# A change to a kernel

A Trainium2 kernel in Tile. Each change is traced through the code before it is run; then its result is given, and at the end why.

## The reference

~~~python
import numpy as np
import jax
import jax.numpy as jnp
def _softmax(x, axis=-1):
    return jax.nn.softmax(x, axis=axis)
def _gelu(x):
    return jax.nn.gelu(x, approximate=True)
def _silu(x):
    return jax.nn.silu(x)
def _sigmoid(x):
    return jax.nn.sigmoid(x)
def _layernorm(x, axis=-1, eps=1e-05):
    m = jnp.mean(x, axis=axis, keepdims=True)
    v = jnp.var(x, axis=axis, keepdims=True)
    return (x - m) / jnp.sqrt(v + eps)
def _scatter_add(tgt, idx, src, axis=0):
    return tgt.at[idx].add(src)
def _segment_sum(src, seg, n):
    return jax.ops.segment_sum(src, seg, n)
kernel_name = 'mk_cond_resid_d1_seqx_r4_8c6c49'
def setup_inputs(seed: int=0):
    np.random.seed(seed)
    _w = jnp.asarray
    def _rec_inputs():
        import jax
        import jax.numpy as jnp
        _rk = jax.random.key(seed)
        x = -0.0002928 + 1 * jax.random.normal(jax.random.fold_in(_rk, 1), (64, 64, 256), jnp.float32)
        _lenS = 64 - jax.random.randint(jax.random.fold_in(_rk, 7), (64,), 0, max(1, 64 // 4) + 1, jnp.int32)
        _lenS2 = 64 - jax.random.randint(jax.random.fold_in(_rk, 8), (64,), 0, max(1, 64 // 4) + 1, jnp.int32)
        cond_256 = -0.106481 + 1.03144 * jax.random.normal(jax.random.fold_in(_rk, 11), (64, 64), jnp.float32)
        return (x, cond_256)
    x, cond_256 = _rec_inputs()
    def _L0_cond_setup():
        import jax, jax.numpy as jnp
        import numpy as np
        TOP_K = 2
        EPS = 1e-06
        B, S, H, G, E, M = (2, 512, 256, 64, 8, 512)
        key = jax.random.key(seed)
        ks = jax.random.split(key, 16)
        s_h = 1.0 / np.sqrt(H)
        s_g = 1.0 / np.sqrt(G)
        s_m = 1.0 / np.sqrt(M)
        return {'x': jax.random.normal(ks[0], (B, S, H), jnp.float32), 'genre_embed': jax.random.normal(ks[1], (B, 1, G), jnp.float32), 'rms_w': jnp.ones((H,), jnp.float32), 'wg_W': jax.random.normal(ks[2], (H, E), jnp.float32) * s_h, 'wg_b': jnp.zeros((E,), jnp.float32), 'gg_W': jax.random.normal(ks[3], (G, E), jnp.float32) * s_g, 'gg_b': jnp.zeros((E,), jnp.float32), 'W1': jax.random.normal(ks[4], (E, H, M), jnp.float32) * s_h, 'b1': jnp.zeros((E, M), jnp.float32), 'W2': jax.random.normal(ks[5], (E, M, M), jnp.float32) * s_m, 'b2': jnp.zeros((E, M), jnp.float32), 'W3': jax.random.normal(ks[6], (E, M, H), jnp.float32) * s_m, 'b3': jnp.zeros((E, H), jnp.float32)}
    _L0_cond_all = _L0_cond_setup()
    _L0_cond_in = {k: v for k, v in _L0_cond_all.items() if k in ('rms_w', 'wg_W', 'wg_b', 'gg_W', 'gg_b', 'W1', 'b1', 'W2', 'b2', 'W3', 'b3')}
    del _L0_cond_all
    return {'x': x, 'cond_256': cond_256, 'L0_cond_rms_w': _L0_cond_in['rms_w'], 'L0_cond_wg_W': _L0_cond_in['wg_W'], 'L0_cond_wg_b': _L0_cond_in['wg_b'], 'L0_cond_gg_W': _L0_cond_in['gg_W'], 'L0_cond_gg_b': _L0_cond_in['gg_b'], 'L0_cond_W1': _L0_cond_in['W1'], 'L0_cond_b1': _L0_cond_in['b1'], 'L0_cond_W2': _L0_cond_in['W2'], 'L0_cond_b2': _L0_cond_in['b2'], 'L0_cond_W3': _L0_cond_in['W3'], 'L0_cond_b3': _L0_cond_in['b3']}
def reference(x, cond_256, L0_cond_rms_w, L0_cond_wg_W, L0_cond_wg_b, L0_cond_gg_W, L0_cond_gg_b, L0_cond_W1, L0_cond_b1, L0_cond_W2, L0_cond_b2, L0_cond_W3, L0_cond_b3):
    import jax
    import jax.numpy as jnp
    def _L0_cond_ref(x, genre_embed, rms_w, wg_W, wg_b, gg_W, gg_b, W1, b1, W2, b2, W3, b3):
        import jax, jax.numpy as jnp
        import numpy as np
        TOP_K = 2
        EPS = 1e-06
        E = W1.shape[0]
        var = jnp.mean(x * x, axis=-1, keepdims=True)
        xn = rms_w * (x * jax.lax.rsqrt(var + EPS))
        gate = xn @ wg_W + wg_b + (genre_embed @ gg_W + gg_b)
        gate_w = jax.nn.softmax(gate, axis=-1)
        topk_w, topk_i = jax.lax.top_k(gate_w, TOP_K)
        cw = jnp.sum(jax.nn.one_hot(topk_i, E, dtype=x.dtype) * topk_w[..., None], axis=-2)
        h1 = jax.nn.relu(jnp.einsum('bsh,ehm->bsem', x, W1) + b1)
        h2 = jax.nn.relu(jnp.einsum('bsem,emn->bsen', h1, W2) + b2)
        out_e = jnp.einsum('bsen,enh->bseh', h2, W3) + b3
        return jnp.einsum('bseh,bse->bsh', out_e, cw)
    x = x + _L0_cond_ref(x, cond_256[:, None, :], L0_cond_rms_w, L0_cond_wg_W, L0_cond_wg_b, L0_cond_gg_W, L0_cond_gg_b, L0_cond_W1, L0_cond_b1, L0_cond_W2, L0_cond_b2, L0_cond_W3, L0_cond_b3)
    return x
_drawn_inputs = setup_inputs
def setup_inputs(seed=0):
    import zlib
    import numpy as np
    out = dict(_drawn_inputs(seed))
    spreads = {'L0_cond_rms_w': (1.0, 0.2),
     'L0_cond_wg_b': (0.0, 0.1),
     'L0_cond_gg_b': (0.0, 0.1),
     'L0_cond_b1': (0.0, 0.32),
     'L0_cond_b2': (0.0, 0.1),
     'L0_cond_b3': (0.0, 0.1)}
    factors = {}
    for name, (base, spread) in spreads.items():
        noise = np.random.default_rng([zlib.crc32(name.encode()), seed]).standard_normal(out[name].shape)
        drawn = base * np.exp(spread * noise) if base else spread * noise
        out[name] = jnp.asarray(drawn.astype(out[name].dtype))
    for name, factor in factors.items():
        out[name] = (out[name] * factor).astype(out[name].dtype)
    return out
~~~

## The kernel

This version passes the check below. Parts that the changes do not touch are left out, as marked.

~~~python
from contextlib import ExitStack
import numpy as np
import concourse.bass as bass
import concourse.tile as tile
from concourse import mybir
from concourse.bass import ts
from concourse.masks import make_identity
from concourse._compat import with_exitstack
F32 = mybir.dt.float32
F16 = mybir.dt.float16
F32R = mybir.dt.float32r
I32 = mybir.dt.int32
# ... lines 13 to 15 left out
EPS = 1e-6
# ... lines 17 to 77 left out
):
    nc = tc.nc
    V = nc.vector
    P = 128
    B, S, H = x.shape
    G = cond.shape[1]
    E, _, M = W1.shape
    NT = B * S
    NI = NT // P
    TPB = 4
    NG = NI // TPB
    HC = H // P
    MC = M // P
    REP = P // B
    TOPK = 2
    NA = 8
    GA = NA // TPB
    NB = NI - NA
# ... lines 96 to 101 left out
    HALF = 2
    EXS = range(1, E, 3)
    SEL = slice(EXS.start, EXS.stop, EXS.step)
    FE = len(EXS)
    F = HALF * FE
    MID = BT - 0.5
    NREST = (NPAIR - max(FE - E + TOPK, 0) * BT + E * (BT - 1)) // BT
# ... lines 109 to 112 left out
    GC = 16
    NCH = TOPK * NI // GC
    xrows = x.rearrange("b s h -> (b s) h")
    orows = out.rearrange("b s h -> (b s) h")
    xr = xrows.rearrange("(p i) h -> p i h", p=P)
# ... lines 118 to 120 left out
    const = ctx.enter_context(tc.tile_pool(name="const", bufs=1))
    wall = ctx.enter_context(tc.tile_pool(name="wall", bufs=1))
    psum = ctx.enter_context(tc.tile_pool(name="psum", bufs=1, space=bass.MemoryType.PSUM))
    PB = [psum.tile([P, 512], F32, tag=f"pb{k}", name=f"pb{k}") for k in range(8)]
    def buf(pool, shape, name, dt=F32):
        return pool.tile(shape, dt, tag=name, name=name)
    rings = {}
    def ring(pool, shape, tag, bufs, b, dt=F32):
        if tag not in rings:
            rings[tag] = [buf(pool, shape, f"{tag}_{k}", dt) for k in range(bufs)]
        return rings[tag][b % bufs]
    rwT = const.tile([P, HC], F32, name="rwT")
    wg_in = const.tile([P, HC, E], F32, name="wg_in")
    cond_sb = const.tile([B, G], F32, name="cond_sb")
    gg_sb = const.tile([G + 2, E], F32, name="gg_sb")
    b3_sb = const.tile([P, E, H], F32, name="b3_sb")
    w1r = [wall.tile([P, HC, M], F32, name=f"w1r{k}") for k in range(RING)]
    w2r = [wall.tile([P, MC, M], F32, name=f"w2r{k}") for k in range(RING)]
    w3r = [wall.tile([P, MC, H], F32, name=f"w3r{k}") for k in range(RING)]
    front = ExitStack()
    head = front.enter_context(tc.tile_pool(name="head", bufs=1, side="right", reuse_waits="tile"))
    xTh = head.tile([P, 4, TPB * P], F32, name="xTh")
    big = head.tile([P, NG - GA, TPB, H], F32, name="big")
# ... lines 144 to 148 left out
    ident = const.tile([P, P], F32, name="ident")
    make_identity(nc, ident)
    nc.gpsimd.dma_start(cond_sb, cond)
    nc.gpsimd.dma_start(gg_sb[G : G + 1, :], gg_b.unsqueeze(0))
    nc.gpsimd.dma_start(gg_sb[G + 1 : G + 2, :], wg_b.unsqueeze(0))
    one = const.tile([P, 1], F32, name="one")
    V.memset(one, 1.0)
    onesr, tri, ntri = (head.tile([P, P], F32R, name=a) for a in ("ones", "tri", "ntri"))
    V.tensor_copy(onesr, one.to_broadcast([P, P]))
    ones = onesr.bitcast(F32)
# ... lines 159 to 161 left out
    neg = const.tile([P, 1], F32, name="neg")
    V.memset(neg, -1.0)
    nc.gpsimd.affine_select(
        out=ntri, in_=neg.to_broadcast([P, P]), pattern=[[1, P]], compare_op=ALU.is_ge, fill=0.0, base=0, channel_multiplier=-1
    )
    both = head.tile([P, P // 2], F32, name="both")
    nc.gpsimd.tensor_tensor(both, ident[:, 0 : P // 2], ident[:, P // 2 : P], ALU.add)
# ... lines 169 to 176 left out
    iot = const.tile([P, 1], F32, name="iot")
    nc.gpsimd.iota(iot, [[0, 1]], base=0, channel_multiplier=1, allow_small_or_imprecise_dtypes=True)
    eidx = const.tile([P, E], F32, name="eidx")
    nc.gpsimd.iota(eidx, [[1, E]], base=0, channel_multiplier=0, allow_small_or_imprecise_dtypes=True)
    tidx = const.tile([P, NREST], F32, name="tidx")
    tile16 = const.tile([P, NREST], F16, name="tile16")
# ... lines 183 to 187 left out
        nc.inline_tensor(np.array(known, np.float32), name="shapes").ap(),
    )
    OFFA = NT // 2 - 4
    assert OFFA % NI >= NA
    toka = const.tile([P, NA], F32, name="toka")
    nc.gpsimd.iota(toka, [[1, NA]], base=-OFFA, channel_multiplier=NI, allow_small_or_imprecise_dtypes=True)
    tokc = const.tile([P, NI], F32, name="tokc")
    nc.gpsimd.iota(tokc, [[1, NI]], base=1, channel_multiplier=NI, allow_small_or_imprecise_dtypes=True)
    tokv = const.tile([P, NI], F32, name="tokv")
    nc.gpsimd.tensor_scalar(tokv, tokc, float(NT // 2), float(-NT - 1), ALU.is_gt, ALU.mult)
    tok16 = const.tile([P, NI], F16, name="tok16")
# ... lines 199 to 205 stand in the diff
    vT = const.tile([P, 2, E, MC], F32, name="vT")
    xin = [big[:, j % (NG - GA)] for j in range(NG)]
    def load_x(j, n=1):
        k = j % (NG - GA)
        nc.sync.dma_start(
            big[:, k : k + n], xr[:, j * TPB : (j + n) * TPB, :].rearrange("p (j k) h -> p j k h", j=n)
        )
    gx = head
    def t2(name, n, dt=F32):
        return buf(gx, [P, n], name, dt)
    def t3(name, n):
# ... lines 217 to 219 left out
    cw8B = t3("cw8B", NI)
    warm, ggate = te("warm"), te("ggate")
    wg_sb = buf(gx, [P, HC, 32], "wg_sb")
    condT = buf(gx, [G + 2, B, REP], "condT")
    ss = t2("ss", NI)
    graw = t3("graw", NI)
    gTf = buf(wall, [P, SLOTS * H], "gTs")
    gTs = gTf[:, 0 : TPB * P]
    sqs = {"A": buf(gx, [P, H], "sqA", F16), "V": buf(gx, [P, H], "sqV", F16)}
    TB = [PB[k] for k in (0, 1, 2, 5, 4, 6)]
    def squares(i, eng):
        xi = xin[i // TPB][:, i % TPB, :]
        if eng == "A":
            nc.scalar.activation(sqs[eng], xi, AF.Square, accum_out=ss[:, i : i + 1])
        else:
            V.tensor_tensor_reduce(sqs[eng], xi, xi, 1.0, 0.0, ALU.mult, ALU.add, ss[:, i : i + 1])
# ... lines 236 to 243 stand in the diff
            return xTh[:, n]
        return bigf[:, 2 * TPB * H + (n - 4) * TPB * P :][:, 0 : TPB * P]
    def turn_copy(n, eng, bank):
        tp, xTc = TB[bank], turned(n)
        if eng == "V":
            V.tensor_copy(xTc, tp)
        else:
            nc.scalar.copy(xTc, tp)
    def gates(c, bufs):
        for q, n in enumerate(bufs):
            nc.tensor.matmul(
                PB[3][32 * q : 32 * q + 32, :],
# ... lines 256 to 260 left out
    def gates_2(bufs, bank):
        for q, ns in enumerate(bufs):
            for c, n in enumerate(ns):
                r = 32 * (2 * c + q)
                nc.tensor.matmul(bank[r : r + 32, :], lhsT=wg_sb[:, c, :], rhs=turned(n), start=True, stop=True)
    def upright_2(dst):
        gtp = dst[:, 0 : TPB * P // 2].rearrange("p (k r) -> p k r", k=TPB)
        for k in range(TPB):
            nc.tensor.matmul(gtp[:, k], lhsT=gTs[:, ts(k, P)], rhs=both, start=True, stop=True)
        return gtp.rearrange("p k (q e) -> p q k e", q=2)[:, :, :, 0:E]
    def upright():
        gtp = PB[7].rearrange("p (k r) -> p k r", k=TPB)
        for k in range(TPB):
            nc.tensor.transpose(gtp[:, k], gTs[:, ts(k, P)], ident)
        return gtp.rearrange("p k (q e) -> p q k e", q=TPB)[:, :, :, 0:E]
# ... lines 276 to 284 stand in the diff
            n = self.n
            self.t = {a: t2(f"{a}{z}", n) for a in ("var", "y", "t", "rstd", "den", "d2")}
            self.gate, self.w = t3(f"gate{z}", n), t3(f"w{z}", n)
            self.oh, self.pr = (buf(gx, [P, TOPK, n * E], f"{a}{z}") for a in ("oh", "pr"))
            self.ohe = self.oh.rearrange("p k (e i) -> p k e i", e=E)
            self.pre = self.pr.rearrange("p k (e i) -> p k e i", e=E)
            self.slot = self.gate.rearrange("p i e -> p (i e)").rearrange("p (e i) -> p e i", e=E)
            self.incr = buf(gx, [P, 1 + E * n], f"inc{z}", F32R)
            self.inc = self.incr.bitcast(F32)
            V.tensor_copy(self.incr[:, 0:1], fresh[:, 0, 1:2])
            self.off = PB[6 if z == "A" else 7][:, 448 : 448 + 2 * E + 1]
            self.adj, self.tot = self.off[:, 0:E], self.off[:, E : 2 * E + 1]
            self.cw8 = cw8B[:, i0:i1, :] if z == "B" else t3("cw8A", n)
            same = gTs[:, 0 : n * (E + 1)] if z == "B" else t2("same", n * (E + 1))
            self.same = same.rearrange("p (i e) -> p i e", i=n)
            if z == "A":
                V.memset(same, 0.0)
        def over_e(self, t):
            return t.unsqueeze(2).to_broadcast([P, self.n, E])
        def over_i(self, t):
# ... lines 305 to 340 stand in the diff
            ms = []
            for k, (g, top) in enumerate(zip((gf, left), tops)):
                V.tensor_tensor_scan(
                    top, fresh[:, 0 : self.n].rearrange("p i e -> p (i e)"), g, 0.0, ALU.add, ALU.max
                )
                top = top.rearrange("p (i e) -> p i e", e=E)
                m = top[:, :, E - 1]
                ms.append(m)
                yield
                if k == 0:
                    nc.gpsimd.tensor_tensor(self.w, gate, self.over_e(m), ALU.subtract)
                V.tensor_tensor(self.same[:, :, 1:], top, self.over_e(m), ALU.is_equal)
                yield
                oh = self.ohe[:, k].rearrange("p e i -> p i e")
                V.tensor_tensor(oh, self.same[:, :, 1:], self.same[:, :, 0:E], ALU.subtract)
                yield
                if k == 0:
                    V.scalar_tensor_tensor(
                        left.rearrange("p (i e) -> p i e", e=E), oh, -BIG, gate, ALU.mult, ALU.add
# ... lines 360 to 366 stand in the diff
            nc.tensor.matmul(self.adj, lhsT=ntri, rhs=at[:, 0:E], start=False, stop=True)
        def totals(self):
            at = self.incr[:, 0 : 1 + E * self.n : self.n]
            nc.tensor.matmul(self.tot, lhsT=ones, rhs=at.bitcast(F32), start=True, stop=True)
        def pick(self, dst, es=slice(0, E)):
            n = len(range(E)[es])
            V.tensor_tensor(
                self.pre[:, :, 0:n],
                self.slot[:, es].unsqueeze(1).to_broadcast([P, TOPK, n, self.n]),
                self.ohe[:, :, es],
                ALU.mult,
# ... lines 378 to 390 stand in the diff
            nc.gpsimd.tensor_tensor(self.cw8, by_token[0], self.over_e(self.t["den"]), ALU.mult)
            nc.gpsimd.tensor_tensor(self.w, by_token[1], self.over_e(self.t["d2"]), ALU.mult)
            nc.gpsimd.tensor_tensor(self.cw8, self.cw8, self.w, ALU.add)
            nc.gpsimd.dma_start(cwd.rearrange("(p i) e -> p i e", p=P)[:, i0 : i0 + cw8.shape[1], :], cw8)
    pA, pB = Part("A", 0, NA), Part("B", NA, NI)
    lo16A = t2("lo16A", GC, F16)
    mv1A = buf(gx, [P, GC, FE], "mv1A", F16)
    mvA = buf(gx, [P, GC, F], "mvA", F16)
    mvAh = mvA.rearrange("p g (e h) -> p g e h", h=HALF)
    second, lowA = t2("second", GC, F16), t2("lowA", GC, F16)
    totA1 = t2("totA1", E + 1)
    sa = t2("sa", NREST)
    fills, loads, fetches = [], [], []
    def load_weights(q, parts=(0, 1, 2)):
        e = EXS[q]
        for k in parts:
            dst, src = (
                (w1r[q], W1[e].rearrange("(p c) m -> p c m", c=HC)),
                (w2r[q], W2[e].rearrange("(c p) n -> p c n", p=P)),
# ... lines 410 to 416 stand in the diff
            squares(left.pop(0), "V")
    def first_part():
        rw2 = gTs[0:HC, 0:P]
        load_x(0)
        nc.scalar.dma_start(wg_in, wg_W.rearrange("(c p) e -> p c e", p=P))
        load_x(1)
        nc.scalar.dma_start(rw2, rms_w.rearrange("(c p) -> c p", c=HC))
        load_x(2, 2)
        nc.scalar.dma_start(gg_sb[0:G, :], gg_W)
        load_x(4, 2)
        nc.scalar.sqrt(warm, ones[:, 0:E])
# ... lines 428 to 445 stand in the diff
        for c in range(HC):
            V.tensor_scalar(wg_sb[:, c, 0:E], wg_in[:, c, :], rwT[:, c : c + 1], None, ALU.mult)
        turn_copy(0, "V", 0)
        turn(0, 1, 1, "A", 1)
        turn(1, 0, 2, "V", 2)
# ... lines 451 to 473 stand in the diff
        row_numbers(1)
        turn_pe(GA, 1, 0)
        next(chosen)
# ... lines 477 to 502 stand in the diff
        pA.pick(lo16A.rearrange("p (k i) -> p k i", k=TOPK), SEL)
        V.tensor_tensor(lowA, lo16A, lo16A, ALU.mult)
        side = lo16A.unsqueeze(2).to_broadcast([P, GC, FE])
        V.scalar_tensor_tensor(mvAh[:, :, :, 0], side, 0.0, mv1A, ALU.is_lt, ALU.mult)
        nc.gpsimd.tensor_scalar(second, lo16A, 0.0, None, ALU.is_gt)
        nc.gpsimd.tensor_tensor(mvAh[:, :, :, 1], mv1A, second.unsqueeze(2).to_broadcast([P, GC, FE]), ALU.mult)
        tabA = PB[7][:, 0:F]
        GH = GC // 4
        for g0 in range(0, GC, GH):
            hs = slice(g0, g0 + GH)
            V.tensor_tensor(
                ohA[:, :, hs], iotx[:, :, hs], lowA[:, hs].unsqueeze(1).to_broadcast([P, P, GH]), ALU.is_equal
# ... lines 515 to 522 stand in the diff
    def other_loads():
        tick = nc.gpsimd.tensor_copy(t2("tick", 1), iot)
        load_weights(0, (2,))
        load_weights(1, (0,))
        tc.add_manual_dep(
            loads[2].ins,
            tick.ins.name,
            mybir.DependencyInfo(mybir.DependencyClass.Sync, mybir.DependencyReason.DATA),
            reason="the first two tiles' rows go first",
        )
        nc.sync.dma_start(b3_sb[:, 0:2], b3[0:2].unsqueeze(0).to_broadcast([P, 2, H]))
        load_weights(1, (1, 2))
        fills.append(nc.sync.dma_start(our[:, 0:NA, :], xr[:, 0:NA, :]))
        load_weights(2)
        nc.sync.dma_start(b3_sb[:, 2:E], b3[2:E].unsqueeze(0).to_broadcast([P, E - 2, H]))
        for k in range(NF):
            fill(k)
    def second_part():
        for t in xgR:
            nc.gpsimd.memset(t[:, SLOTS - 1], 0.0)
        nc.gpsimd.tensor_copy(
            swap.rearrange("p (b k) -> p b k", k=NQ), ident.rearrange("p (k b) -> p b k", b=SQ)
# ... lines 545 to 566 stand in the diff
            graw[:, NA + 4 * TPB : NI, :].rearrange("p (q k) e -> p q k e", q=2), upright_2(PB[6])
        )
    mms = []
    def table(n=TOPK * NI):
        while mms and mms[0][2] < n:
            lo, hi, g = mms.pop(0)
            nc.tensor.matmul(PB[7][:, 0:NREST], lhsT=lo, rhs=hi, start=(g == 0), stop=(g == TOPK * NI - 1))
    def token_numbers(half):
# ... lines 575 to 581 stand in the diff
        yield
        token_numbers(1)
        more, low = te("more"), buf(gx, [P, FE, NA], "low")
        V.tensor_tensor(more, totA1[:, 1:], totA1[:, 0:E], ALU.subtract)
        V.tensor_scalar(more[:, SEL], more[:, SEL], float(-HALF * BT), 0.0, ALU.add, ALU.max)
        V.tensor_scalar(
            low, pA.slot[:, SEL], HALF * BT - MID, float(-4 * NPAIR - HALF * BT), ALU.is_lt, ALU.mult
        )
        yield
        pB.ranks()
        pB.totals()
# ... lines 593 to 595 left out
        nb_i, hf_i = te("nb_i", I32), te("hf_i", I32)
# ... lines 597 to 600 left out
        sl = buf(gx, [P, TOPK, NI], "sl")
        def across(t):
            return t.unsqueeze(1).to_broadcast([P, E, E])
        def down(t):
            return t.unsqueeze(2).to_broadcast([P, E, E])
        V.tensor_tensor(mm, more, pB.tot[:, 1:], ALU.add)
        V.tensor_tensor(mm, mm, pB.tot[:, 0:E], ALU.subtract)
        V.tensor_scalar(nb_i, mm, float(BT - 1), None, ALU.add)
        V.scalar_tensor_tensor(key, mm, float(E), eidx, ALU.mult, ALU.subtract)
        V.tensor_scalar(nb_i, nb_i, BT.bit_length() - 1, None, ALU.arith_shift_right)
        V.tensor_tensor(cmp, across(key), down(key), ALU.is_gt)
        V.tensor_copy(nbf, nb_i)
        V.scalar_tensor_tensor(offs, pB.adj, -1.0, more, ALU.add, ALU.add)
        V.tensor_tensor(hot, cmp, across(nbf), ALU.mult)
        V.tensor_reduce(base, hot, AX.X, ALU.add)
        V.scalar_tensor_tensor(offs, base, float(BT), offs, ALU.mult, ALU.add)
        V.tensor_scalar(top, base, float(BT), MID, ALU.mult, ALU.add)
        V.tensor_tensor(pB.slot, pB.inc[:, 1:].rearrange("p (e i) -> p e i", e=E), pB.along(offs), ALU.add)
        V.tensor_tensor(pA.slot, pA.slot, pA.along(top), ALU.add)
        V.scalar_tensor_tensor(pA.slot[:, SEL], pA.slot[:, SEL], float(-HALF * BT), low, ALU.add, ALU.add)
        pB.pick(sl[:, :, NA:NI])
        yield
        pA.pick(sl[:, :, 0:NA])
        slf = sl.rearrange("p k i -> p (k i)")
        N2 = TOPK * NI
        sli, sub = t2("sli", N2, I32), t2("sub", N2, I32)
# ... lines 627 to 629 left out
        V.tensor_scalar(sli, sli, P.bit_length() - 1, None, ALU.arith_shift_right)
        V.tensor_scalar(sub16, sub, 0.5, None, ALU.add)
        V.tensor_tensor(lo16, sub16, sub16, ALU.mult)
        V.tensor_copy(hi16, sli)
        tab = PB[7][:, 0:NREST]
        LW, HW = P * GC // 2, NREST * GC // 2
        wides = [None] + [buf(head, [P, GC, NREST], f"wide{k}", F16) for k in range(1, NCH)]
        for c in range(NCH):
# ... lines 638 to 642 left out
            if c == NCH - 1:
                pB.weights()
                pB.spread(cwdR, cw8B, 0)
            if c >= 3:
                table((c - 2) * GC)
            hi, i0 = hi16[:, cols].unsqueeze(2).to_broadcast([P, GC, NREST]), c * GC % NI
            V.tensor_tensor(ohl, iotx, lo16[:, cols].unsqueeze(1).to_broadcast([P, P, GC]), ALU.is_equal)
            V.tensor_tensor(
                ohh, tile16.unsqueeze(1).to_broadcast([P, GC, NREST]), wides[c] if c else hi, ALU.is_equal
            )
            V.tensor_tensor(ohv, ohh, tokw[:, i0 : i0 + GC], ALU.mult)
            for g in range(GC):
                mms.append((ohl[:, :, g], ohv[:, g, :], c * GC + g))
            if c == 0:
                V.tensor_tensor(top, base, nbf, ALU.add)
                V.tensor_scalar(key, base, iot, None, ALU.is_le)
                V.scalar_tensor_tensor(key, top, iot, key, ALU.is_le, ALU.subtract)
                V.tensor_tensor_reduce(top, key, eidx, -1.0, 0.0, ALU.mult, ALU.add, turn_e)
                V.tensor_copy(ebt, turn_e)
                yield
                for k in range(1, NCH):
                    his = hi16[:, k * GC : (k + 1) * GC]
                    nc.scalar.copy(wides[k], his.unsqueeze(2).to_broadcast([P, GC, NREST]))
                yield
                nc.gpsimd.tensor_copy(cw8B[:, 0:NA, :], pA.cw8)
                pB.exps()
        V.tensor_scalar(hf_i, mm, float(WQ - 1), None, ALU.add)
        V.tensor_reduce(rank, cmp, AX.X, ALU.add)
        V.tensor_scalar(hf_i, hf_i, WQ.bit_length() - 1, None, ALU.arith_shift_right)
        V.tensor_tensor(hot, across(rank), down(eidx), ALU.is_equal)
        V.tensor_copy(hf, hf_i)
        V.tensor_tensor(cmp, hot, across(hf), ALU.mult)
# ... lines 675 to 679 left out
        V.scalar_tensor_tensor(some_okk, some_vm, 0.0, shp[:, 2 * E : 2 * E + 1], ALU.is_equal, ALU.mult)
        yield
        table()
        V.tensor_scalar(sa, tab, 0.0, float(NT + 1), ALU.is_le, ALU.mult)
        V.scalar_tensor_tensor(idxR, tab, -1.0, sa, ALU.add, ALU.add)
        gather_unit(F)
        turned, idxf = PB[7][:, P : P + NREST], t2("idxf", NREST)
        marks = PB[7][0:1, 2 * P : 2 * P + NS]
        V.tensor_copy(idxf, idxR)
        yield
        nc.tensor.matmul(turned, lhsT=swap, rhs=idxf, start=True, stop=True)
        nc.tensor.matmul(marks, lhsT=some_okk, rhs=ident[0:NS, 0:NS], start=True, stop=True)
        V.tensor_copy(idxG, turned)
        V.tensor_reduce(prio[0:1], marks, AX.X, ALU.max)
        V.tensor_scalar(nex, prio[0:1], -1.0, float(NS), ALU.mult, ALU.add)
        yield
    run = ctx.enter_context(tc.tile_pool(name="run", bufs=1))
# ... lines 697 to 700 left out
    def parted(n):
        if n <= 4:
            return [n] if n else []
        return list(SPLIT[n]) if n in SPLIT else [4] + parted(n - 4)
    def shapes():
# ... lines 706 to 708 left out
        for ws in SHAPES:
            arm, b0 = list(head), 0
            for r, w in enumerate(ws):
                n = -(-w // WT)
                b, some = b0, []
                if r == 0:
                    b = at
                for k in parted(b0 + n - b):
                    some.append((b, min(k * WT, w - (b - b0) * WT), r))
                    b += k
                b0 += n
                if r:
                    some.sort(key=lambda a: a[1], reverse=r == E - 1)
                arm += some
            yield arm
        yield head + [(b, WT, max(b - sure + 1, 0)) for b in range(at, NREST)]
    ARMS = list(shapes())
# ... lines 726 to 736 left out
    def tiles(u):
        b = u if u < F else F + plan[u - F][0]
        return list(range(b, b + size(u)))
# ... lines 740 to 747 left out
    def index(b):
        return idxA[:, b : b + 1] if b < F else idxR[:, b - F : b - F + 1]
    def fetch(dst, src, b, at=None):
        return nc.gpsimd.indirect_dma_start(
            out=dst,
            out_offset=None,
            in_=src,
            in_offset=bass.IndirectOffsetOnAxis(ap=index(b) if at is None else at, axis=0),
            bounds_check=NT - 1,
            oob_is_err=False,
        )
    tokw = buf(head, [P, NI, NREST], "tokw", F16)
# ... lines 760 to 766 stand in the diff
            fetches.append(fetch(xgR[u % 2][:, k], xrows, b, at))
    NCG = 8
    cgR = buf(run, [P, NCG, SLOTS, E], "cg")
    def gather_cw(u):
        for k, b in enumerate(tiles(u)):
            cg = cgs[b] = cgR[:, u % NCG, k]
            fetch(cg, (cwdA if b < F else cwdR)[:, :], b)
    xT = buf(run, [P, HC, SLOTS, BT], "xT")
    NQ = P // SQ
    shs = gTf.rearrange("p (s k f) -> p s k f", s=SLOTS, k=NQ)
    scr = [tc.dram_tile([SLOTS * P // SQ, P, HC * SQ], F32, name=f"scr{k}") for k in range(3)]
    def half(u, j):
        n = size(u)
        return slice(0, n) if j is None else slice(j * n // 2, (j + 1) * n // 2)
# ... lines 781 to 794 left out
    def transpose_x(u):
# ... lines 796 to 803 left out
        tp = PB[4][:, 0 : HC * BT].rearrange("p (c t) -> p c t", c=HC)
        g = ring(run, [P, H], "xg", 3, bs[0]).rearrange("p (r c) -> p c r", c=HC)
        for c in range(HC):
            nc.tensor.transpose(tp[:, c], g[:, c], ident)
        nc.scalar.copy(xT[:, :, s0, :], tp)
    back = ExitStack()
    room = {}
    def turn_over():
# ... lines 812 to 816 left out
        room["w3"] = [pool.tile([P, MC, H], F32R, name=f"w3{a}") for a in "hld"]
    def expert(u, engine):
        b = tiles(u)[0]
        _, (e,) = nc.values_load_multi_w_load_instructions(
# ... lines 821 to 844 left out
    def stage_1(u):
# ... lines 846 to 854 left out
        bb = ring(run, [P, 2, MC], "bb", 3, group(u))
        V.tensor_copy(bb.unsqueeze(2), vT[:, :, e])
        k = group(u) % RING
        ww[u] = [w1r[k], bb, w2r[k], w3r[k]]
    def scales(u):
        n = size(u)
        cw = ring(run, [P, SLOTS], "cw", 3, u)
        V.tensor_copy(cw[:, 0:n].unsqueeze(2), cgR[:, u % NCG, 0:n, ex[u]])
        for k, b in enumerate(tiles(u)):
            cgs[b] = cw[:, k : k + 1]
    def scaled(u, eng="V"):
        for _ in scaling(u, eng):
            pass
    def scaling(u, eng):
        cws = []
        ww[u].append(cws)
        e = expert(u, mybir.EngineType.Activation) if eng == "A" and u >= F else ex.get(u)
        for k, b in enumerate(tiles(u)):
            cg = cgs.pop(b)
            bc = ring(run, [P, H], "bc", 4, turn_of(u, k))
# ... lines 875 to 879 left out
            if eng == "V":
                V.tensor_scalar(bc, b3e, cw, None, ALU.mult)
            else:
                nc.scalar.mul(bc, b3e, cw)
            cws.append((cw, bc))
            if k == size(u) - 1:
                ex.pop(u, None)
            yield
    def layer1(q, k=None, between=()):
        u = HALF * q
        w1, bb = ww[u][0:2]
        s0, own = slots(u).start, slice(0, HALF) if k is None else slice(k, k + 1)
        cols = xT[:, :, s0 + own.start : s0 + own.stop, :].rearrange("p c s t -> p c (s t)")
        at = slice(own.start * BT, own.stop * BT)
        for m in range(MC):
            ph = PB[m][:, at]
# ... lines 896 to 900 left out
            if m == 2:
                for step in between:
                    step()
    def layer2(q, between):
        _, bb, w2 = ww[HALF * q][0:3]
        for n in range(MC):
            ph = PB[n][:, HALF * BT : 2 * HALF * BT]
# ... lines 908 to 912 left out
            for step in between.get(n, ()):
                step()
# ... lines 915 to 917 left out
    def high_w(dst, src):
        nc.scalar.activation(dst[0], src, AF.Copy, scale=NEAR * FINE)
    def low_w(dst, src):
        V.scalar_tensor_tensor(dst[1], plain(dst[0]), -1.0 / FINE, src, ALU.mult, ALU.add)
    def span_w(dst):
        V.tensor_tensor(dst[2], plain(dst[0]), plain(dst[1]), ALU.subtract)
    def split_w(dst, src):
        high_w(dst, src)
        low_w(dst, src)
        span_w(dst)
# ... lines 928 to 938 left out
    def high_rows(u):
        nc.scalar.activation(xs_of(u)[0], cols_of(u), AF.Copy, scale=NEAR)
    def low_rows(u):
        h, l, _ = xs_of(u)
        V.tensor_tensor(l, cols_of(u), plain(h), ALU.subtract)
    def span_rows(u):
        h, l, d = xs_of(u)
        V.scalar_tensor_tensor(d, plain(l), 1.0 / FINE, plain(h), ALU.mult, ALU.subtract)
    def spans(t3, u):
        h, l, d = (t[:, :, 0 : width(u)] for t in t3)
        V.scalar_tensor_tensor(d, plain(l), 1.0 / FINE, plain(h), ALU.mult, ALU.subtract)
# ... lines 950 to 953 left out
    def near(u, l, n):
        ws, xs = (w1l, xl) if l == 0 else (room["w2"], room["h1"])
        bank, k = PB[n][:, 0 : width(u)], HC if l == 0 else MC
        for c in range(k):
            for t in (0, 1):
                nc.tensor.matmul(
                    bank,
# ... lines 961 to 966 left out
        nc.scalar.activation(bank, bank, AF.Identity, bias=ww[u][1][:, l, n : n + 1], scale=1.0 + 1.0 / FINE)
    def cross(u, l, n):
        ws, xs = (w1l, xl) if l == 0 else (room["w2"], room["h1"])
        bank, k = PB[n][:, 0 : width(u)], HC if l == 0 else MC
        for c in range(k):
            nc.tensor.matmul(
                bank,
# ... lines 974 to 979 left out
        if l == 0:
            nc.scalar.activation(hs_of(u, n)[0], bank, AF.Relu, scale=NEAR)
            lows(u, room["h1"], n)
        elif fine(u, ending[0]):
            nc.scalar.activation(room["h2"][0][:, n, 0 : width(u)], bank, AF.Relu, scale=NEAR)
            lows(u, room["h2"], n)
        else:
            nc.scalar.activation(native(u)[:, n, 0 : width(u)], bank, AF.Relu)
# ... lines 988 to 993 left out
    def lows(u, t3, n):
        h, l = (t[:, n, 0 : width(u)] for t in t3[0:2])
        V.scalar_tensor_tensor(l, PB[n][:, 0 : width(u)], 0.0, plain(h), ALU.max, ALU.subtract)
    def transpose_part(u, j):
        some = range(size(u))[half(u, j)]
        cs = slice(some[0] * BT, (some[-1] + 1) * BT)
        h, l, _ = (t[:, :, cs] for t in xl)
        for c in range(HC):
            bank = ((PB[4], PB[7]), (PB[0], PB[1]))[j][c]
            for k in some:
                g = xgR[u % 2][:, k].rearrange("p (r c) -> p c r", c=HC)
                nc.tensor.transpose(bank[:, ts(k, P)], g[:, c], ident)
            nc.scalar.activation(h[:, c], bank[:, cs], AF.Copy, scale=NEAR)
            V.tensor_tensor(l[:, c], bank[:, cs], plain(h[:, c]), ALU.subtract)
        if j:
            span_rows(u)
    ys = [buf(run, [P, SLOTS, H], f"ys{a}") for a in "EO"]
    def y_of(u, k):
        if F - 3 <= u < F:
            return ring(run, [P, H], "xg", 3, u)
        if u in ends and k < 3:
            return ring(run, [P, H], "xg", 3, k)
        return ys[u % 2][:, slots(u).start + k]
    def sums(u, k):
        if u in ends:
            return PB[4 + k][:, 0:H]
        bank, part = (u % 2, 0) if size(u) == 1 else (k // 2, k % 2)
        return PB[5 + bank][:, ts(part, H)]
    def layer3(u, which=None, order=range(MC), part=range(MC)):
        w3 = ww[u][3]
        for k in which or range(size(u)):
# ... lines 1025 to 1047 left out
    def scale3(u):
        row = b3_sb[:, ex.pop(u)]
        for k in range(0, size(u), 2):
            n = min(2, size(u) - k)
            two = PB[5 + k // 2][:, 0 : n * H].rearrange("p (k h) -> p k h", k=n)
            V.scalar_tensor_tensor(two, two, 1.0 + 1.0 / FINE, row.to_broadcast([P, n, H]), ALU.mult, ALU.add)
    def cross3(u):
# ... lines 1055 to 1065 left out
        ww[u].append([(cgs.pop(b), None) for b in tiles(u)])
    def give(u, which=None):
        bs, cws = tiles(u), ww[u][4]
        if u not in given:
            given[u] = 0
            if u % HALF == 0 if u < F - 4 else u >= F and not follow(u):
                adds.append([])
        for k in which or range(size(u)):
# ... lines 1074 to 1077 left out
            if bc is None:
                nc.scalar.mul(y[0:n], sums(u, k)[0:n], cw[0:n])
            else:
                V.scalar_tensor_tensor(y[0:n], sums(u, k)[0:n], cw[0:n], bc[0:n], ALU.mult, ALU.add)
            given[u] += 1
            if F - 4 <= u < F:
                owed.append((b, y[0:n]))
# ... lines 1085 to 1089 left out
    def pay():
        if len(owed) % HALF == 0:
            adds.append([])
        add_rows(*owed.pop(0))
    def add_rows(b, y):
        add = nc.gpsimd.indirect_dma_start(
            out=orows,
            out_offset=bass.IndirectOffsetOnAxis(ap=index(b)[0 : y.shape[0]], axis=0),
# ... lines 1098 to 1106 left out
        behind = list(adds[-2]) if len(adds) > 1 else [fills[0]]
        if b >= F and not behind_fills:
            behind += fills[1:]
            behind_fills.append(b)
        for a in adds[-1]:
            tc.declare_no_dep(add.ins, a.ins, reason="the tiles are of one expert: no token twice")
        for a in behind:
            tc.add_manual_dep(
# ... lines 1115 to 1117 left out
                reason="a token's row is read and written back",
            )
        adds[-1].append(add)
# ... lines 1121 to 1124 left out
    def fill(k):
        i = NA + k * (NB // NF)
# ... lines 1127 to 1129 left out
        fills.append(f)
    def singles(more):
# ... lines 1132 to 1137 left out
        some(len(left))
        transpose_x(1)
        squares(late.pop(), "A")
        gates_2(((4, 5), (6, 7)), PB[7])
# ... lines 1142 to 1144 left out
        nc.scalar.copy(gTs, PB[7])
        squares(late.pop(), "A")
        layer1(0, 1)
        squares(late.pop(), "A")
# ... lines 1149 to 1156 left out
        for u in (0, 1):
            scaled(u, "A")
# ... lines 1159 to 1168 left out
        scaled(2, "A")
        scaled(3, "A")
# ... lines 1171 to 1197 left out
        scaled(4, "A")
        layer3(4)
        give(4)
    def row(u, last):
# ... lines 1202 to 1248 left out
        else:
            scaled(u - 1, "A")
# ... lines 1251 to 1289 left out
        elif not fine(u, last):
            scaled(u, "A")
# ... lines 1292 to 1322 left out
    def routing():
        next(other, None)
# ... lines 1325 to 1333 left out
    with tc.manual_schedule():
# ... lines 1335 to 1339 left out
        pA.spread(cwdA, pA.cw8, 0)
        gather(2)
        singles(routing)
        _, (arm,) = nc.values_load_multi_w_load_instructions(
# ... lines 1344 to 1346 left out
            skip_runtime_bounds_check_because="the number of a shape of the tail",
        )
        tc.switch_hint({e: arm for e in ENGS if e != ACT}, len(ARMS), "tail")
        hints.append(lambda: tc.switch_hint({ACT: arm}, len(ARMS), "tail"))
        steps(F, CUT, F + len(plan))
    kept = (ww, ex, cgs, given)
    state = [{k: list(v) if isinstance(v, list) else v for k, v in d.items()} for d in kept]
    done, due = [list(a) for a in adds], list(owed)
    for k in tc.Switch(arm, len(ARMS), hint="tail"):
        for d, old in zip(kept, state):
            d.clear()
            d.update({b: list(v) if isinstance(v, list) else v for b, v in old.items()})
        adds[:] = [list(a) for a in done]
# ... lines 1360 to 1370 left out
def kernel(**inputs):
# ... lines 1372 to 1378 left out
    for name in _INS:
        a = _np.ascontiguousarray(inputs[name])
        arrays[f"in_{name}_dram"] = a
        args.append(nc.dram_tensor(f"in_{name}_dram", a.shape, _mybir.dt.from_np(a.dtype), kind="ExternalInput").ap())
    for i, (shape, dtype) in enumerate(_OUTS):
        dt = _mybir.dt.from_np(_np.dtype(dtype))
        args.append(nc.dram_tensor(f"out_{i}_dram", shape, dt, kind="ExternalOutput").ap())
# ... lines 1386 to 1390 left out
~~~

## The check

Each version is built for the chip and then run in the instruction-level simulator with its race detector on. The run must end, and the outputs must be finite and agree with the reference within bounds. A version can fail by a data race, a semaphore race, a deadlock, NaN or inf, wrong values, a read of memory that it has not written, or a refusal by the build. The simulator fills memory that was never written with NaN and refuses most reads of bytes that still belong to an earlier tile. Tile gives a tile its slot at its first write; tiles of one tag take their slots in the order in which the code first writes them, while other ready work may be reordered; a deadlock over slots is found when the kernel is built. The race detector takes semaphore waits and drains, with what follows from them, as order. Queue order serves between TensorE's matmuls and transposes, except in the row-tile case below; on another engine it does not order a compute instruction's write after an earlier compute instruction's read, whatever the distance. It also counts as data races, when nothing orders them, two engines on one PSUM bank and 32-partition quadrant, reads included; two matmuls from different row tiles of one tiling mode into one bank and quadrant; and two Pool instructions in which different Q7 cores both read or both write the same 16 partitions, the cores being counted from each operand's start partition. A wait on an engine's compute instruction covers its earlier compute instructions. Most reads of SBUF or PSUM bytes last written under another tensor's name are refused, padding included.

## Change 1, to the kernel above

~~~diff
--- before.py
+++ after.py
@@ -199,7 +199,7 @@
     nc.gpsimd.tensor_tensor(tokv, tokv, tokc, ALU.add)
     nc.gpsimd.tensor_copy(tok16, tokv)
     nc.gpsimd.tensor_copy(tile16, tidx)
-    idxA = const.tile([P, F], I32, name="idxA")
+    idxA, idx0 = (const.tile([P, F], I32, name=f"idx{a}") for a in "A0")
     idxR, idxG = (const.tile([P, NREST], I32, name=f"idx{a}") for a in "RG")
     ebt = const.tile([P, 1], I32, name="ebt")
     nex = const.tile([1, 1], I32, name="nex")
@@ -236,8 +236,8 @@
     def turn(j, c, n, eng, bank):
         turn_pe(j, c, bank)
         turn_copy(n, eng, bank)
-    def turn_pe(j, c, bank):
-        for k in range(TPB):
+    def turn_pe(j, c, bank, ks=range(TPB)):
+        for k in ks:
             nc.tensor.transpose(TB[bank][:, ts(k, P)], xin[j][:, k, ts(c, P)], ident)
     def turned(n):
         if n < 4:
@@ -276,9 +276,6 @@
     def row_numbers(half):
         hs = ts(half, P // 2)
         nc.scalar.copy(iotx[:, hs], rows[:, hs].unsqueeze(2).to_broadcast([P, P // 2, GC]))
-    def busy(n, bank=3):
-        for _ in range(n):
-            nc.tensor.transpose(PB[bank][:, P : 2 * P], ident, ident)
     class Part:
         def __init__(self, z, i0, i1):
             self.i0, self.i1, self.n, self.z = i0, i1, i1 - i0, z
@@ -305,36 +302,35 @@
             return t.unsqueeze(1).to_broadcast([P, self.n, E])
         def along(self, t):
             return t.unsqueeze(2).to_broadcast([P, E, self.n])
-        def norm(self, root, between=None):
+        def variance(self):
+            V.tensor_scalar(self.t["var"], ss[:, self.i0 : self.i1], 1.0 / H, EPS, ALU.mult, ALU.add)
+        def norm(self):
             var, y, t = (self.t[a] for a in ("var", "y", "t"))
-            V.tensor_scalar(var, ss[:, self.i0 : self.i1], 1.0 / H, EPS, ALU.mult, ALU.add)
-            if root:
-                nc.scalar.sqrt(t, var)
-                if between:
-                    between()
-                V.reciprocal(y, t)
-            else:
-                V.tensor_scalar(t.bitcast(I32), var.bitcast(I32), 1, None, ALU.arith_shift_right)
-                V.tensor_scalar(y.bitcast(I32), t.bitcast(I32), -1.0, float(0x5F3759DF), ALU.mult, ALU.add)
-            n = 1 if root else 3
-            for k in range(n):
+            self.variance()
+            V.tensor_scalar(t.bitcast(I32), var.bitcast(I32), 1, None, ALU.arith_shift_right)
+            V.tensor_scalar(y.bitcast(I32), t.bitcast(I32), -1.0, float(0x5F3759DF), ALU.mult, ALU.add)
+            for k in range(3):
                 V.scalar_tensor_tensor(t, y, -0.5, var, ALU.mult, ALU.mult)
                 V.tensor_tensor(t, t, y, ALU.mult)
-                V.scalar_tensor_tensor(self.t["rstd"] if k == n - 1 else y, t, 1.5, y, ALU.add, ALU.mult)
+                V.scalar_tensor_tensor(self.t["rstd"] if k == 2 else y, t, 1.5, y, ALU.add, ALU.mult)
+        def twice_root(self):
+            var, y, t = (self.t[a] for a in ("var", "y", "t"))
+            V.reciprocal(y, t)
+            V.tensor_tensor(y, var, y, ALU.mult)
+            V.tensor_tensor(t, t, y, ALU.add)
+        def scaled_bias(self):
+            V.scalar_tensor_tensor(
+                self.w, self.over_e(self.t["t"]), 0.5, self.over_i(ggate), ALU.mult, ALU.mult
+            )
         def choose(self, raw):
             gate, left, rstd = self.gate, self.pr[:, 0], self.t["rstd"]
             if raw is None:
                 V.tensor_tensor(gate, graw[:, self.i0 : self.i1, :], self.over_e(rstd), ALU.mult)
+                yield
+                V.tensor_tensor(gate, gate, self.over_i(ggate), ALU.add)
             else:
-                q = raw.shape[1]
-                V.tensor_tensor(
-                    gate.rearrange("p (q k) e -> p q k e", q=q),
-                    raw,
-                    self.over_e(rstd).rearrange("p (q k) e -> p q k e", q=q),
-                    ALU.mult,
-                )
-            yield
-            V.tensor_tensor(gate, gate, self.over_i(ggate), ALU.add)
+                by4 = (t.rearrange("p (q k) e -> p q k e", q=raw.shape[1]) for t in (gate, self.w))
+                V.tensor_tensor(next(by4), raw, next(by4), ALU.add)
             yield
             gf = gate.rearrange("p i e -> p (i e)")
             tops = (self.pr[:, 1], self.cw8.rearrange("p i e -> p (i e)"))
@@ -360,7 +356,14 @@
                     )
                     yield
             V.tensor_tensor_scan(self.incr[:, 1:], self.oh[:, 0], self.oh[:, 1], 0.0, ALU.add, ALU.add)
-            V.tensor_tensor(self.t["d2"], ms[1], ms[0], ALU.subtract)
+            if raw is None:
+                V.tensor_tensor(self.t["d2"], ms[1], ms[0], ALU.subtract)
+            else:
+                V.reciprocal(rstd, self.t["t"])
+                nc.gpsimd.tensor_tensor(self.w, self.w, self.over_e(rstd), ALU.mult)
+                yield
+                V.tensor_tensor(self.t["d2"], ms[1], ms[0], ALU.subtract)
+                V.tensor_tensor(self.t["d2"], self.t["d2"], rstd, ALU.mult)
         def ranks(self):
             at = self.incr[:, 0 : 1 + E * self.n : self.n]
             nc.tensor.matmul(self.adj, lhsT=tri, rhs=at[:, 1:], start=True, stop=False)
@@ -378,13 +381,15 @@
             )
             with nc.allow_low_precision(reason="at most one term of the sum is not 0, and ranks are exact"):
                 V.tensor_reduce(dst, self.pre[:, :, 0:n].rearrange("p k e i -> p k i e"), AX.X, ALU.add)
-        def exps(self):
-            nc.scalar.activation(self.w, self.w, AF.Exp)
-            nc.scalar.activation(self.t["d2"], self.t["d2"], AF.Exp)
-        def weights(self):
+        def exps(self, scale=1.0, which=(0, 1)):
+            for t in [(self.w, self.t["d2"])[k] for k in which]:
+                nc.scalar.activation(t, t, AF.Exp, scale=scale)
+        def weights(self, between=()):
             den, d2 = self.t["den"], self.t["d2"]
             V.tensor_reduce(den, self.w, AX.X, ALU.add)
             V.reciprocal(den, den)
+            for step in between:
+                step()
             V.tensor_tensor(d2, d2, den, ALU.mult)
         def spread(self, cwd, cw8, i0):
             by_token = [self.ohe[:, k].rearrange("p e i -> p i e") for k in range(TOPK)]
@@ -410,7 +415,7 @@
                 (w3r[q], W3[e].rearrange("(c p) h -> p c h", p=P)),
             )[k]
             loads.append(nc.sync.dma_start(dst, src))
-    left = [NA + i for i in (0, 4, 5, 2, 3)] + list(range(NA + 8, NI - 3))
+    left = [NA + i for i in (0, 4, 5, 2, 3, 1)] + list(range(NA + 8, NI - 3))
     late = list(range(NI - 3, NI))
     def some(n):
         for _ in range(n):
@@ -428,18 +433,17 @@
         V.memset(wg_sb, 0.0)
         V.memset(condT[G : G + 2, :, :], 1.0)
         V.memset(cw8B, 0.0)
-        for k in range(3):
-            V.memset(ring(run, [P, H], "xg", 3, k), 0.0)
         V.memset(cgR, 0.0)
         V.tensor_scalar(iot16, iotr, 0.5, None, ALU.add)
         V.tensor_tensor(rows, iot16, iot16, ALU.mult)
         nc.gpsimd.dma_start(cwdA.rearrange("(p i) e -> p i e", p=P)[:, NA:NI, :], cw8B[:, NA:NI, :])
-        for n in (TPB, TPB, TPB, TPB, TPB, TPB, 2, 1, 1, 1):
-            dst = PB[3][:, 0 : n * P].rearrange("p (k c) -> p k c", k=n)
-            nc.tensor.matmul(dst, lhsT=onesr, rhs=onesr.unsqueeze(1).to_broadcast([P, n, P]), start=True, stop=True)
+        for n in (TPB, TPB, TPB, TPB, TPB, TPB, TPB, TPB, 1, 1, 1):
+            lhs, rhs = (nc.const_aps.tensor(1.0, (P, k * P), mybir.dt.bfloat16) for k in (1, n))
+            nc.tensor.matmul(PB[3][:, 0 : n * P], lhsT=lhs, rhs=rhs, start=True, stop=True)
         rwp, cps, gps = PB[7][:, P : P + HC], PB[6][0:G, 2 * P : 2 * P + B], PB[7][:, 3 * P : 3 * P + E]
-        for i in (2, 3):
+        for i in (2, 3, 1):
             squares(i, "A")
+        squares(0, "V")
         turn_pe(0, 0, 0)
         nc.tensor.transpose(rwp, rw2, ident[:HC, :HC])
         V.tensor_copy(rwT, rwp)
@@ -451,23 +455,25 @@
         squares(TPB + 2, "A")
         turn(1, 1, 3, "A", 3)
         squares(TPB + 3, "A")
-        squares(1, "A")
         nc.tensor.transpose(cps, cond_sb, ident[:B, :B])
-        for i in (0, TPB, TPB + 1):
+        for i in (TPB, TPB + 1):
             squares(i, "V")
-            if i == TPB:
-                V.tensor_copy(condT[0:G], cps.unsqueeze(2).to_broadcast([G, B, REP]))
         for j in range(NG - GA, NG):
             load_x(j)
         nc.sync.dma_start(vecs[0 : E * MC, :], b1.rearrange("e (c p) -> (e c) p", p=P))
         nc.sync.dma_start(vecs[E * MC : 2 * E * MC, :], b2.rearrange("e (c p) -> (e c) p", p=P))
         load_weights(0, (0, 1))
         gates_2(((0, 1), (2, 3)), PB[3])
+        pA.variance()
+        nc.scalar.sqrt(pA.t["t"], pA.t["var"])
+        V.tensor_copy(condT[0:G], cps.unsqueeze(2).to_broadcast([G, B, REP]))
         nc.scalar.copy(gTs[:, 0 : 2 * P], PB[3][:, 0 : 2 * P])
-        pA.norm(True, lambda: nc.scalar.copy(gTs[:, 2 * P :], PB[3][:, 2 * P :]))
+        V.tensor_copy(gTs[:, 2 * P :], PB[3][:, 2 * P :])
         turn(GA, 0, 0, "A", 0)
         nc.tensor.matmul(gps, lhsT=condT.rearrange("g b r -> g (b r)"), rhs=gg_sb, start=True, stop=True)
+        pA.twice_root()
         V.tensor_copy(ggate, gps)
+        pA.scaled_bias()
         row_numbers(0)
         chosen = pA.choose(upright_2(PB[4]))
         turn(GA + 1, 0, 1, "A", 1)
@@ -477,26 +483,21 @@
         turn_pe(GA + 1, 1, 4)
         for q in (2, 3):
             turn(GA + q, 0, q, "A", q)
+        for _ in range(8):
+            next(chosen)
+        pA.ranks()
         turn_pe(GA + 2, 1, 1)
-        for _ in chosen:
-            pass
-        busy(3, 7)
-        pA.ranks()
         V.tensor_tensor(
             mv1A.rearrange("p (k i) e -> p k i e", k=TOPK),
             pA.ohe[:, :, SEL].rearrange("p k e i -> p k i e"),
             toka.unsqueeze(1).unsqueeze(3).to_broadcast([P, TOPK, NA, FE]),
             ALU.mult,
         )
-        pA.exps()
+        pA.exps(2.0, (0,))
         gates(0, range(4))
-        turn_pe(GA + 3, 1, 2)
-        busy(3, 7)
         turn_copy(0, "A", 0)
         turn_copy(1, "A", 4)
         turn_copy(2, "A", 1)
-        for i in (6, 7):
-            squares(NA + i, "A")
         V.scalar_tensor_tensor(
             pA.slot, pA.inc[:, 1:].rearrange("p (e i) -> p e i", e=E), -1.0 - MID, pA.along(pA.adj), ALU.add, ALU.add
         )
@@ -515,8 +516,13 @@
             )
             for g in range(g0, g0 + GH):
                 nc.tensor.matmul(tabA, lhsT=ohA[:, :, g], rhs=mvA[:, g, :], start=(g == 0), stop=(g == GC - 1))
+            turn_pe(GA + 3, 1, 2, (g0 // GH,))
+        for _ in chosen:
+            pass
         pA.totals()
         turn_copy(3, "A", 2)
+        pA.exps(2.0, (1,))
+        V.tensor_scalar(idx0, tabA, float(OFFA), None, ALU.add)
         V.tensor_scalar(sa[:, 0:F], tabA, 0.0, float(NT), ALU.is_equal, ALU.mult)
         V.scalar_tensor_tensor(idxA, tabA, float(OFFA), sa[:, 0:F], ALU.add, ALU.add)
         V.tensor_copy(totA1, pA.tot)
@@ -545,22 +551,22 @@
         )
         j0 = GA + 4
         vps = PB[4][:, 384 : 384 + 2 * E * MC]
-        pA.weights()
-        some(1)
+        pA.weights((lambda: some(1),))
         nc.tensor.transpose(vps, vecs, ident[: 2 * E * MC, : 2 * E * MC])
         V.tensor_copy(vT.rearrange("p l e c -> p (l e c)"), vps)
-        squares(NA + 1, "A")
         turn(j0, 0, 4, "A", 1)
         some(2)
         turn(j0 + 1, 0, 6, "A", 0)
         gates(1, range(4))
         nc.scalar.copy(gTs, PB[3])
+        squares(NA + 6, "A")
         some(2)
         turn(j0, 1, 5, "V", 3)
         turn(j0 + 1, 1, 7, "V", 5)
         transpose_x(0)
         raw = upright()
         nc.scalar.copy(graw[:, NA : NA + 4 * TPB, :].rearrange("p (q k) e -> p q k e", q=4), raw)
+        squares(NA + 7, "A")
         some(4)
     def last_upright():
         nc.scalar.copy(
@@ -575,7 +581,7 @@
         cs = ts(half, NI // 2)
         nc.scalar.copy(tokw[:, cs], tok16[:, cs].unsqueeze(2).to_broadcast([P, NI // 2, NREST]))
     def rest():
-        pB.norm(False)
+        pB.norm()
         V.memset(pB.same[:, :, 0:1], 0.0)
         for _ in pB.choose(None):
             pass
@@ -760,7 +766,7 @@
     swap = buf(head, [P, P], "swap")
     xgR = [buf(run, [P, SLOTS, H], f"xg{a}") for a in "EO"]
     def gather(b):
-        fetches.append(fetch(ring(run, [P, H], "xg", 3, b), xrows, b))
+        fetches.append(fetch(ring(run, [P, H], "xg", 3, b), xrows, b, idx0[:, b : b + 1]))
     def gather_unit(u):
         for k, b in enumerate(tiles(u)):
             at = idxG[:, b - F : b - F + 1] if u > F else None
~~~

### Trace

1. The hunks in order.
   - `idx0` is a second [P, F] int32 const tile.
   - `turn_pe` gains `ks`, and `busy` goes.
   - `norm` is split. Part A gets `variance`, `twice_root` and `scaled_bias` on `t`, `y`, `w`. `choose` for A works on unnormalised gates.
   - The tail of `choose` puts `rstd` and a `yield` before `d2`.
   - `exps` takes a scale and `which`, and `weights` takes `between`.
   - `left` gains `NA + 1`.
   - The "xg" memsets go, and the warm-up matmuls use bf16 constants in PB[3].
   - `squares` calls for items 0, 1, `NA+1`, `NA+6` and `NA+7` move.
   - The A chain is reordered. `turn_pe(GA+3, 1, 2, ...)` goes inside the table loop, and the rest of `chosen` after it.
   - `idx0` is written from `tabA`, and `gather` uses it.

2. Sizes: E=8, NT=4096, NI=32, NA=8, `EXS` = 1, 4, 7, so FE=3 and F=6. `idx0` costs 32 bytes per partition (24 rounded up) and `busy` had none; no space sum is made.

3. Does `gather` still write every row of the "xg" ring without the memsets? A row without a token has `tabA` = 0. Then `idx0` = OFFA = 2044, a legal row below `bounds_check=NT - 1`. A used row holds toka = 32p + i - 2044, and adding OFFA gives 32p + i. toka is never 0, because 2044 % 32 = 28 is not below NA. So all 128 rows are written with finite x. Scatter and weight fetch still use `idxA`, where an empty slot gets 2044 + 4096, out of bounds, over `V.memset(cgR, 0.0)`. This closes.

4. Is the unnormalised algebra right? `t` = s from `nc.scalar.sqrt`, `y` = 1/s, then var/s, and `t` = s + var/s, which is about 2·sqrt(var). `scaled_bias` gives w = sqrt(var)·ggate. `gate = raw + w` is sqrt(var) times the old gate, so the order of experts holds. `rstd` = 1/t is half the inverse root, and `exps(2.0, ...)` makes up the 2. In `V.tensor_tensor(next(by4), raw, next(by4), ALU.add)` Python evaluates gate first and w last. At most one input is PSUM. The algebra closes.

5. Variance inputs for A: ss[0..7] come from `for i in (2, 3, 1)`, `squares(0, "V")`, TPB+2, TPB+3 and `(TPB, TPB + 1)`, all before `pA.variance()`, and `load_x(6)`, `load_x(7)` are issued after the squares. This closes.

6. Where does the generator stand after each `next`? Yields for A: (1) after the gate add. For k=0: (2) after the scan, (3) after `same`, (4) after `oh`, (5) after `left`. For k=1: (6), (7), (8). Then the `incr` scan, `V.reciprocal(rstd, ...)`, the Pool multiply of `w`, and (9). One `next(chosen)` plus `for _ in range(8)` makes nine, so it stops at (9). `incr`, `oh` and `w` are ready for `pA.ranks()` and `pA.exps(2.0, (0,))`. Only `d2` remains.

7. What does the late `d2` read? `V.tensor_tensor(self.t["d2"], ms[1], ms[0], ALU.subtract)`. `tops = (self.pr[:, 1], self.cw8...)`, so ms[0] is `top[:, :, E - 1]` of `pr[:, 1]`: flat elements 7, 15, 23, 31, ..., 63. ms[1] lies in `cw8A`, which nothing touches before `spread`.

8. Is `pr` rewritten between? Before the table loop stands `pA.pick(lo16A..., SEL)`, which writes `self.pre[:, :, 0:n]` with n = 3. `pre` is `pr` viewed as (e i) with i = 8, so for k=1 it writes flat elements 0..23 of `pr[:, 1]`. `for _ in chosen` comes after the loop, so after this write. Elements 7, 15 and 23 are then pick products. Before the change `for _ in chosen` ran ahead of `pick`, so `d2` was safe. Tile's dependencies follow this program order, so no race arises: the overwritten value is simply read.

9. What do those elements hold? Flat 7 is e-index 0, i=7: slot[expert 1, i=7] times ohe[k=1, expert 1, i=7]. Flat 15 and 23 are experts 4 and 7 at i=7. So tokens i=0, 1, 2 of every partition get a wrong ms[0]. Where the one-hot is 0, `d2` loses the subtraction of the best gate, and exp gives exp(g2) instead of exp(g2 - g1): finite and wrong.

10. Where the one-hot is 1, the value is the slot: inc - 1 - MID + adj, i.e. rank - 127.5 if BT is 128 (P matches the row compare). On partition p about 2p pairs of an expert precede (16 pairs per partition over 8 experts). For p below about 19 the slot is under -89. Then `d2` = m1 + about 90 to 127, times `rstd` (about 0.5), and the activation scales by 2: the exponent exceeds 88.7. Three experts, about 19 partitions and a 1/8 chance each give some seven such tokens. `exp` overflows fp32 to inf there.

11. Does the inf spread? `weights` multiplies `d2` by a finite `den`, leaving inf. `spread` forms `by_token[1] * over_e(d2)`, where the zeros of the one-hot times inf are NaN. That goes to `cw8` and `cwdA`, and by `gather_cw` to the tokens' rows.

12. The moved squares: `turned(n)` for n≥4 starts at 2·TPB·H = 2048. Taking `bigf` as `big` flattened (its line is left out), n=4 covers items 8 and 9, and n=7 items 14 and 15. `left` now pops 8, then 12, 13, 10, 11, and item 9 only in `some(4)`, after `turn(j0, 0, 4, ...)` has overwritten it. `squares(NA + 7, "A")` also follows `turn(j0 + 1, 1, 7, ...)`. Both would give a finite, wrong variance: a second fault, later and milder. `squares(NA + 6)` precedes that turn and is fine.

13. The remaining places: `turn_pe(GA + 3, 1, 2, (g0 // GH,))` runs four times, k = 0..3, into TB[2] = PB[2], while `tabA` accumulates in PB[7]. The other bank keeps the group's written bits, and `turn_copy(3, "A", 2)` follows. `pA.totals()` writes columns 480 onward of PB[6], after the ranks are read. The bf16 constants are 128×128 against at most 128×512, one bank in fp32. These close.

14. Ranking: the overwritten ms[0] is certain on every schedule and comes first. Its values are partly finite and wrong, but low-ranked second choices at i=7 push exp past fp32's range, so inf and then NaN should appear in the weights and in output rows. Were no such token present, the outcome would be wrong values. The forecast is inf or NaN.

Verdict before the run: it produces NaN or inf (chance of passing: 3 in 100).

### Result

The version produced NaN or inf.

~~~text
NonfiniteError: dt.float32@d2A_171_set:[[8, 128], [1, 8]]_acted has 6 nonfinite elements, 0.5859375%
~~~

## Trying a fix

Steps 7 to 11 found it: the message's d2A, 8 by 128 and "acted" on by exp, has 6 nonfinite elements, near step 10's seven. The subtraction must precede `pA.pick(..., SEL)`, so it goes before the ninth yield. Step 12's late squares of items 9 and 15 are mended too.

~~~diff
--- before.py
+++ after.py
@@ -362,6 +362,6 @@
                 V.reciprocal(rstd, self.t["t"])
                 nc.gpsimd.tensor_tensor(self.w, self.w, self.over_e(rstd), ALU.mult)
+                V.tensor_tensor(self.t["d2"], ms[1], ms[0], ALU.subtract)
                 yield
-                V.tensor_tensor(self.t["d2"], ms[1], ms[0], ALU.subtract)
                 V.tensor_tensor(self.t["d2"], self.t["d2"], rstd, ALU.mult)
         def ranks(self):
@@ -416,5 +416,5 @@
             )[k]
             loads.append(nc.sync.dma_start(dst, src))
-    left = [NA + i for i in (0, 4, 5, 2, 3, 1)] + list(range(NA + 8, NI - 3))
+    left = [NA + i for i in (0, 1, 4, 5, 2, 3)] + list(range(NA + 8, NI - 3))
     late = list(range(NI - 3, NI))
     def some(n):
@@ -552,5 +552,5 @@
         j0 = GA + 4
         vps = PB[4][:, 384 : 384 + 2 * E * MC]
-        pA.weights((lambda: some(1),))
+        pA.weights((lambda: some(2),))
         nc.tensor.transpose(vps, vecs, ident[: 2 * E * MC, : 2 * E * MC])
         V.tensor_copy(vT.rearrange("p l e c -> p (l e c)"), vps)
@@ -561,4 +561,5 @@
         nc.scalar.copy(gTs, PB[3])
         squares(NA + 6, "A")
+        squares(NA + 7, "A")
         some(2)
         turn(j0, 1, 5, "V", 3)
@@ -567,5 +568,4 @@
         raw = upright()
         nc.scalar.copy(graw[:, NA : NA + 4 * TPB, :].rearrange("p (q k) e -> p q k e", q=4), raw)
-        squares(NA + 7, "A")
         some(4)
     def last_upright():
~~~

The difference is now taken while `pr[:, 1]` still holds the maxima, so exp sees a value not above zero. Items 8 and 9 are squared before turn 4, 12 and 13 before turn 6, 10 and 11 before turn 5, and 14 and 15 before turn 7. No tile is added, and the earlier squares read only loaded rows. The left-out lines and a fault hidden behind the non-finite one remain the risk; a pass is likely. Chance of passing: 85 in 100.

The patched version passed the check.

The pass confirms that subtracting before the ninth `yield` cures the overflow; the product with `rstd` stays late, and no part of the change is given up except the late places of two squares. The hunks for items 9 and 15 guess at the left-out `bigf` and were not tested alone, so "are mended too" is not proven. "must precede" is too strong: `pick` could write other scratch. The patched version was not run on a chip.

## Why change 1 failed

The rule comes from the code: a view taken before a suspension is read after its buffer is rewritten. Before the change `for _ in chosen` ran out ahead of `pick`, which protected the subtraction. Tile orders the accesses as written, so a chip would compute from the same overwritten bytes (not run).

The trace in hindsight. Steps 6 to 8 decided it, and step 10's estimate of about seven overflows is close to the reported count.

Step 13 is false in "columns 480 onward": `off` starts at 448 and `tot` is `off[:, E : 2 * E + 1]`, so columns 456 to 464.

Step 12's "second fault" rests on the left-out `bigf`. No printed run shows it: the failing run stopped at the exp result, and the patched version moved those squares together with the subtraction. Its pass does not show whether they had to move. Step 11's path to NaN in output rows was not run either.

To carry over. When a generator's remaining steps are moved later in a kernel, list every view that it holds across the yield where it now waits and reads later, and check that no call now placed in between, such as `pick` on a shared scratch buffer, writes those elements.
